# A change to a kernel

A Trainium2 kernel in raw Bass. Each change is traced through the code before it is run; then its result is given, and at the end why.

## The inputs

From the reference program:

~~~python
kernel_name = 'mk_cond_seq_d2_seqx_r2_47a4c6'
~~~

The reference program's inputs, by name, type and shape:

~~~text
x: float32 [8, 512, 512]
cond_2048: float32 [8, 1024]
mask_BxS_ik0: int32 [8, 512]
L0_cond_norm_scale: float32 [512]
L0_cond_norm_bias: float32 [512]
L0_cond_Wq: float32 [512, 512]
L0_cond_bq: float32 [512]
L0_cond_Wk: float32 [512, 512]
L0_cond_bk: float32 [512]
L0_cond_Wv: float32 [512, 512]
L0_cond_bv: float32 [512]
L0_cond_film_emb_W: float32 [1024, 1024]
L0_cond_film_emb_b: float32 [1024]
L0_cond_film_norm_scale: float32 [512]
L0_cond_film_norm_bias: float32 [512]
L0_cond_film_out_W: float32 [512, 512]
L0_cond_film_out_b: float32 [512]
L1_cond_ln1_g: float32 [512]
L1_cond_ln1_b: float32 [512]
L1_cond_Wqkv: float32 [512, 1536]
L1_cond_bqkv: float32 [1536]
L1_cond_Wproj: float32 [512, 512]
L1_cond_bproj: float32 [512]
L1_cond_W_ada: float32 [1024, 1536]
L1_cond_b_ada: float32 [1536]
L1_cond_W_in: float32 [512, 2048]
L1_cond_W_conv: float32 [1024, 1, 4]
L1_cond_b_conv: float32 [1024]
L1_cond_W_x: float32 [1024, 96]
L1_cond_W_dt: float32 [64, 1024]
L1_cond_b_dt: float32 [1024]
L1_cond_A_log: float32 [1024, 16]
L1_cond_D_param: float32 [1024]
L1_cond_W_out: float32 [1024, 512]
L1_cond_ln2_g: float32 [1024]
L1_cond_ln2_b: float32 [1024]
L1_cond_W_full: float32 [1024, 512]
L1_cond_b_full: float32 [512]
~~~

## The kernel

This version passes the check below. Parts that the changes do not touch are left out, as marked.

~~~python
from contextlib import ExitStack
import numpy as np
import concourse.bass as bass
from concourse import mybir
ALU = mybir.AluOpType
ACT = mybir.ActivationFunctionType
F32 = mybir.dt.float32
I32 = mybir.dt.int32
AX = mybir.AxisListType.X
P = 128
B, T, D, E = 8, 512, 512, 1024
TT, DC, EC = T // P, D // P, E // P
H0, DH0 = 16, 32
H1, DH1 = 8, 64
DI, N, RANK, TAPS = 1024, 16, 64, 4
IC = DI // P
XD = RANK + 2 * N
EPS = 1e-5
EXP_AND_LN = "natural_log_exp_and_others"
LN_NEAR_1 = "natural_log"
MASKED = -float(2 ** 100)
VECTORS = [
# ... lines 23 to 28 left out
COL, NCOL = {}, 0
# ... lines 30 to 33 left out
NCUR = VALID + TT
class Link:
    def __init__(self, eng, sem, per):
        self.eng, self.sem, self.per = eng, sem, per
    def begin(self, b, n=0):
        self.base, self.n = b * self.per, n
    def __call__(self, ins):
        ins.then_inc(self.sem, 1)
        self.n += 1
        self.eng.wait_ge(self.sem, self.base + self.n)
    def end(self):
        assert self.n == self.per, (self.n, self.per)
class Ring:
    def __init__(self, banks, full, emptied, uses):
        assert len(uses) % 2 == 0
        self.banks, self.full, self.emptied, self.uses = banks, full, emptied, uses
        self.names = [name for name, _ in uses]
    def bank(self, use):
        return self.banks[self.names.index(use) % 2]
    def at(self, b, use):
        return b * len(self.uses) + self.names.index(use) + 1
    def done(self, b, use):
        i = self.names.index(use)
        mine = [k for k, (_, e) in enumerate(self.uses) if e == self.uses[i][1]]
        return self.emptied[self.uses[i][1]], b * len(mine) + (mine.index(i) + 1)
    def wait_free(self, pe, b, use):
        i = self.names.index(use) - 2
        if i >= 0:
            pe.wait_ge(*self.done(b, self.names[i]))
        elif not (isinstance(b, int) and b == 0):
            mine = [k for k, (_, e) in enumerate(self.uses) if e == self.uses[i][1]]
            pe.wait_ge(self.emptied[self.uses[i][1]], b * len(mine) - (len(mine) - 1 - mine.index(len(self.uses) + i)))
def build(nc, a, out):
    ctx = ExitStack()
    with ctx:
        def sem(name, c=ctx):
            return c.enter_context(nc.semaphore(name))
        def sb(name, shape, dt=F32, c=ctx):
            return c.enter_context(nc.sbuf_tensor(name, shape, dt))
        x1_d = nc.dram_tensor("x1_d", (B, T, D), F32, kind="Internal").ap()
        xm_d = nc.dram_tensor("xm_d", (B, P, DC, T), F32, kind="Internal").ap()
        attn_d = nc.dram_tensor("attn_d", (B, T, D), F32, kind="Internal").ap()
        gate_d = nc.dram_tensor("gate_d", (B, D), F32, kind="Internal").ap()
        b_d = nc.dram_tensor("b_d", (B, N, T), F32, kind="Internal").ap()
        bank = [ctx.enter_context(nc.psum_tensor(f"bank{i}", [P, 512], F32)) for i in range(8)]
# ... lines 79 to 84 left out
        def col(name, c):
            return cols[:, COL[name] + c:COL[name] + c + 1]
        w_l0, w_l1 = sb("w_l0", [P, 4 * DC * D]), sb("w_l1", [P, 4 * DC * D])
        W, at = {}, 0
# ... lines 89 to 98 left out
        def load(eng, name):
            return eng.dma_start(W[name], a[name].rearrange("(c p) n -> p c n", p=P))
        with ExitStack() as early:
            X = sb("X", [P, TT, D], c=early)
# ... lines 103 to 105 left out
def setup(nc, a, bank, ident, cols, bq8, aneg, convw, per_batch, gate_d, X, load, arrived):
    ctx = ExitStack()
    with ctx:
        def sem(name):
            return ctx.enter_context(nc.semaphore(name))
        def sb(name, shape, dt=F32):
            return ctx.enter_context(nc.sbuf_tensor(name, shape, dt))
# ... lines 113 to 150 left out
            def _(pool):
                nc.gpsimd.memset(zeros[:], 0.0).then_inc(zeroed, 1)
                pool.wait_ge(zeroed, 1)
                nc.gpsimd.affine_select(out=ident[:], in_=zeros[:], compare_op=ALU.not_equal, fill=1.0, base=0,
                                        pattern=[[-1, P]], channel_multiplier=1).then_inc(ident_done, 1)
            @block.scalar
            def _(act):
                act.dma_start(aneg[:], a["L1_cond_A_log"].rearrange("(c p) n -> p c n", p=P)).then_inc(par_in, 16)
                act.dma_start(convw[:], a["L1_cond_W_conv"].rearrange("(c p) o k -> p c (o k)", p=P)).then_inc(par_in, 16)
                act.dma_start(wada[:], a["L1_cond_W_ada"].rearrange("(c p) n -> p c n", p=P)).then_inc(ada_in, 16)
                act.dma_start(ada_bias[:], a["L1_cond_b_ada"].rearrange("(o n) -> o n", o=1).to_broadcast([B, 3 * D])).then_inc(ada_in, 16)
                act.wait_ge(cond_in, 16)
                nc.scalar.activation(scond[:], cond[:], ACT.Silu).then_inc(silu_done, 1)
                act.wait_ge(par_in, 32)
                nc.scalar.activation(aneg[:], aneg[:], ACT.Exp).then_inc(a_exp, 1)
# ... lines 166 to 225 left out
def attend(nc, a, bank, ident, cols, col, bq8, per_batch, x1_d, xm_d, attn_d, X, W, load, arrived):
    ctx = ExitStack()
    with ctx:
        def sem(name):
            return ctx.enter_context(nc.semaphore(name))
        def sb(name, shape, dt=F32):
            return ctx.enter_context(nc.sbuf_tensor(name, shape, dt))
        wqkv, wproj = W["L1_cond_Wqkv"], W["L1_cond_Wproj"]
        bias = {k: sb(f"bias_{k}", [P, D]) for k in ("q", "v", "film", "v1", "proj")}
        H = sb("H", [P, TT, D])
        NT = sb("NT", [P, DC, T])
        KT = sb("KT", [P, DC, T])
        Q = sb("Q", [P, TT, D])
        QT = sb("QT", [P, DC, T])
        V = sb("V", [P, TT, D])
        ATT = sb("ATT", [P, DC, P])
# ... lines 242 to 248 left out
        XM = sb("XM", [P, DC, T])
        Q2, K2 = sb("Q2", [P, DC, T]), sb("K2", [P, DC, T])
        V2 = sb("V2", [P, TT, D])
        PR = sb("PR", [P, 2, TT, T])
        PT = sb("PT", [P, TT, T])
# ... lines 254 to 278 left out
        O_V, O_PV, O_P = 0, 4, 12
# ... lines 280 to 284 left out
        SLOTS = 1 + H1 * TT
        def l0_alone(l0, n):
            for g in range(SLOTS):
                l0(n, g)
# ... lines 289 to 291 left out
                def load_mask(n):
                    sp.wait_ge(mbias_done, n)
                    sp.dma_start(mask[:], a["mask_BxS_ik0"][bass.ds(n, 1), :].to_broadcast([P, T])).then_inc(mask_in, 16)
                def load_x(n):
                    stored, normed = sp.to_reg(n * 16), sp.to_reg(n * TT)
                    sp.wait_ge(x1_out, stored)
                    sp.wait_ge(x1hat, normed)
                    sp.dma_start(X[:], a["x"][n].rearrange("(t p) d -> p t d", p=P)).then_inc(x_in, 16)
                def store_l0(n):
                    sp.wait_ge(m1_done, n * M1 + M1)
                    sp.dma_start(x1_d[n].rearrange("(t p) d -> p t d", p=P), X[:]).then_inc(x1_out, 16)
                    sp.wait_ge(t1_done, n * T1 + T1)
                    sp.dma_start(xm_d[n], XM[:]).then_inc(xm_out, 16)
                def store_l1(b):
                    sp.wait_ge(o_done, b * O + O)
                    sp.dma_start(attn_d[b].rearrange("(t p) d -> p t d", p=P), H2[:]).then_inc(attn_out, 16)
# ... lines 308 to 343 left out
                def inv_std(n, i):
                    act.wait_ge(ln_var, n * 3 + i + 1)
                    nc.scalar.activation(rt[:], veps[:], ACT.Ln).then_inc(ln_ln, 1)
                    act.wait_ge(ln_ln, n * 3 + i + 1)
                    nc.scalar.activation(rs[:], rt[:], ACT.Exp, scale=-0.5).then_inc(ln_r0, 1)
# ... lines 349 to 399 left out
                    def probabilities(h, t):
                        act.wait_ge(smax, b * SC + h * TT + t + 1)
                        if h >= 2 and t == 0:
                            act.wait_ge(pt_full, b * PTN + (h - 1) * TT)
                        nc.scalar.activation(PR[:, h % 2, t, :], sc_bank[t % 2][:], ACT.Exp, bias=nsmax[:, h % 2, t:t + 1],
                                             accum_out=rsum[:, h, t:t + 1]).then_inc(pexp, 1)
# ... lines 406 to 427 left out
                def variance(src):
                    for t in range(TT):
                        last = nc.vector.bn_stats(stats[:, t, :], src[:, t, :])
                    link0(last)
                    nc.vector.memset(spare[:], 0.0)
                    for t in range(TT):
                        last = nc.vector.bn_aggr(mv[:, t, :], stats[:, t, :])
                    link0(last)
                    nc.vector.tensor_scalar(veps[:], mv[:, :, 1], EPS, None, ALU.add).then_inc(ln_var, 1)
                def norm(n, i, src, dst, ready):
                    dve.wait_ge(ln_r0, n * 3 + i + 1)
                    link0(nc.vector.tensor_tensor(rt[:], rs[:], rs[:], ALU.mult))
                    link0(nc.vector.scalar_tensor_tensor(out=rt[:], in0=rt[:], scalar=-0.5, in1=veps[:], op0=ALU.mult, op1=ALU.mult))
                    link0(nc.vector.scalar_tensor_tensor(out=rs[:], in0=rt[:], scalar=1.5, in1=rs[:], op0=ALU.add, op1=ALU.mult))
                    for t in range(TT):
                        nc.vector.tensor_scalar(dst[:, t, :], src[:, t, :], mv[:, t, 0:1], rs[:, t:t + 1],
                                                ALU.subtract, ALU.mult).then_inc(ready, 1)
                def l0_begin(n):
                    link0.begin(n)
                    dve.wait_ge(x_in, n * 16 + 16)
                    variance(X)
                    dve.wait_ge(t1_full, n * T1)
                    norm(n, 0, X, H, xhat)
# ... lines 451 to 521 left out
                    def score_max(h, t):
                        dve.wait_ge(sc_full, b * SC + h * TT + t + 1)
                        nc.vector.tensor_reduce(nsmax[:, h % 2, t:t + 1], sc_bank[t % 2][:], AX, ALU.max, negate=True).then_inc(smax, 1)
                    def head_out(h):
                        dve.wait_ge(pexp, b * SC + (h + 1) * TT)
                        link1(nc.vector.reciprocal(rrec[:, h, :], rsum[:, h, :]))
                        dve.wait_ge(o_full, b * O + O_PV + h + 1)
                        nc.vector.tensor_tensor(H2[:, :, h * DH1:(h + 1) * DH1],
                                                o_bank[:, 0:TT * DH1].rearrange("p (t d) -> p t d", d=DH1),
                                                rrec[:, h, :].unsqueeze(2).to_broadcast([P, TT, DH1]), ALU.mult).then_inc(o_done, 1)
# ... lines 532 to 563 left out
                def turn(dst, src, c):
                    for t in range(TT):
                        last = nc.tensor.transpose(dst[:, t * P:(t + 1) * P], src[:, t, c * P:(c + 1) * P], ident[:])
                    return last
                def product(dst, lhs, rhs):
                    for c in range(DC):
                        last = nc.tensor.matmul(dst[:], lhs(c), rhs(c), start=(c == 0), stop=(c == DC - 1))
                    return last
                def l0(n, g):
                    def m1_free(i):
                        pe.wait_ge(m1_done, n * M1 + max(i - 1, 0))
                    def turns(i):
                        pe.wait_ge(t1_done, n * T1 + i)
                    def t1_free(i):
                        pe.wait_ge(t1_done, n * T1 + max(i - 1, 0))
# ... lines 579 to 660 left out
                    def scores(h, t):
                        pe.wait_ge(pexp, b * SC + max(h * TT + t - 1, 0))
                        s = slice(h % 2 * DH1, h % 2 * DH1 + DH1)
                        nc.tensor.matmul(sc_bank[t % 2][:], Q2[s, h // 2, t * P:(t + 1) * P], K2[s, h // 2, :],
                                         start=True, stop=True).then_inc(sc_full, 1)
# ... lines 666 to 707 left out
def mix(nc, a, out, bank, ident, col, aneg, convw, x1_d, xm_d, attn_d, gate_d, b_d, W, load, arrived):
    ctx = ExitStack()
    with ctx:
        def sem(name):
            return ctx.enter_context(nc.semaphore(name))
        def sb(name, shape, dt=F32):
            return ctx.enter_context(nc.sbuf_tensor(name, shape, dt))
        HC, UC = IC // 2, IC // 4
        UNITS = 2 * N
        TURNED = (N + 1) * TT
        w_io, w_out, w_full = W["L1_cond_W_in"], W["L1_cond_W_out"], W["L1_cond_W_full"]
        w_x = sb("w_x", [P, IC, XD])
        w_dt = sb("w_dt", [RANK, DI])
        bias_full = sb("bias_full", [P, D])
        gate = sb("gate", [P, D])
        XM = sb("XM2", [P, DC, T])
        U = sb("U", [P, IC, T])
        G = sb("G", [P, IC, T])
        ZS = sb("ZS", [P, HC, T])
        delta = sb("delta", [P, IC, T])
        DU = sb("DU", [P, IC, T])
        brep = sb("brep", [P, 2, T])
        dA = sb("dA", [P, 2, UC, T])
        HS = sb("HS", [P, 2, HC, T])
        acc = sb("acc", [P, TT, HC * P])
        comb = sb("comb", [P, 2, 2 * D])
        e_abs, lnw = sb("e_abs", [P, T]), sb("lnw", [P, T])
        xdbl = sb("xdbl", [XD, T])
        C = sb("C", [P, TT, N])
# ... lines 737 to 740 left out
        attn_in, x1_in, out_done, brep_in = ([sem(f"{k}{i}") for i in range(2)] for k in ("attn_in", "x1_in", "out_done", "brep_in"))
        b_out = sem("b_out")
        conv0, conv_done, u_done = sem("conv0"), sem("conv_done"), sem("u_done")
        sp_abs, sp_exp, sp_w, sp_ln, du_done = sem("sp_abs"), sem("sp_exp"), sem("sp_w"), sem("sp_ln"), sem("du_done")
        zeroed, ud_done, g_done = sem("zeroed"), sem("ud_done"), sem("g_done")
        dA_done, scanned, dbu_done = sem("dA_done"), sem("scanned"), sem("dbu_done")
        yt_full, acc_done = sem("yt_full"), sem("acc_done")
        ln_var, ln_ln, ln_r0, chat = sem("ln2_var"), sem("ln2_ln"), sem("ln2_r0"), sem("chat")
        silu_done, out_ready = sem("silu2_done"), sem("out_ready")
        own_front, own_delta, own_tail = sem("front_dve"), sem("delta_dve"), sem("tail_dve")
        y_bank = bank[0:4]
        S_O, S_NORM, S_CT, S_F, S_OUT, EVERY = 2, 3, 4, 6, 7, 3
        S_DELTA1 = {1: 4, 4: 5, 7: 6, 10: 7}
        S_Z0, S_Z1 = {3: (0, 1), 13: (2, 3)}, {1: (4, 5), 2: (6, 7)}
        S_XR, S_XD = {4: (0, 1), 5: (2, 3), 6: (4, 5), 7: (6, 7)}, 9
        S_SILU_U = {7: (0, 1, 2, 3), 9: (4, 5, 6, 7)}
        S_DELTA0 = {10: 0, 11: 1, 12: 2, 13: 3}
        FRONT = range(min(S_XR), max(S_DELTA0) + 2)
        def s_out(t):
            return min(S_OUT + EVERY * t, N - 1)
        fv = Ring(bank[4:6], sem("fv_full"), {"act": sem("fv_act"), "dve": sem("fv_dve")},
                  [(f"xr{c}", "act") for c in range(IC)] + [("xd", "dve")] + [(f"dt{c}", "act") for c in range(4)] + [("C", "dve")]
                  + [(k, "act") for k in ("dt4", "z0", "z1", "dt5", "dt6", "dt7", "z2", "z3", "z4", "z5", "z6", "z7")])
        ta = Ring(bank[6:8], sem("ta_full"), {"act": sem("ta_act"), "dve": sem("ta_dve")},
                  [("o0", "dve"), ("c0a", "act"), ("c0b", "act"), ("o1", "dve"), ("f0", "dve"), ("c1a", "act"), ("c1b", "act"),
                   ("o2", "dve"), ("f1", "dve"), ("c2a", "act"), ("c2b", "act"), ("o3", "dve"), ("f2", "dve"), ("c3a", "act"),
                   ("c3b", "act"), ("f3", "dve")])
        def first(j):
            return isinstance(j, int) and j == 0
        with nc.Block() as block:
            @block.sync
            def _(sp):
                def load_xm(n):
                    sp.dma_start(XM[:], xm_d[n]).then_inc(xm_in, 16)
                def store_b(n):
                    sp.wait_ge(*fv.done(n, "xd"))
                    sp.dma_start(b_d[n], xdbl[RANK:RANK + N, :]).then_inc(b_out, 16)
                def load_row(j, b, n, new_batch):
                    used = None if first(j) and n < 2 else sp.to_reg(j * UNITS + 2 * n - 2)
                    if new_batch:
                        stored = sp.to_reg((b + 1) * 16)
                        sp.wait_ge(b_out, stored)
                    if used is not None:
                        sp.wait_ge(dbu_done, used)
                    sp.dma_start(brep[:, n % 2, :], b_d[b, n:n + 1, :].to_broadcast([P, T])).then_inc(brep_in[n % 2], 16)
                def load_attn(p, t):
                    sp.dma_start(comb[:, t % 2, D:2 * D], attn_d[p, t * P:(t + 1) * P, :]).then_inc(attn_in[t % 2], 16)
                def tail(p, g):
                    if g == 0:
                        sp.wait_ge(out_ready, p * TT)
                        sp.dma_start(gate[:], gate_d[bass.ds(p, 1), :].to_broadcast([P, D])).then_inc(gate_in, 16)
                        for t in range(2):
                            load_attn(p, t)
                    for t in range(TT):
                        if g == S_CT + EVERY * t:
                            sp.wait_ge(ta.full, ta.at(p, f"c{t}b"))
                            sp.dma_start(comb[:, t % 2, D:2 * D], x1_d[p, t * P:(t + 1) * P, :]).then_inc(x1_in[t % 2], 16)
                    for t in range(TT):
                        if g == s_out(t):
                            sp.wait_ge(out_ready, p * TT + t + 1)
                            sp.dma_start(out[p, t * P:(t + 1) * P, :], comb[:, t % 2, 0:D]).then_inc(out_done[t % 2], 16)
                            if t + 2 < TT:
                                load_attn(p, t + 2)
                def half0(b, p):
                    for g in range(N):
                        load_row(b * 2 + (g + 2) // N, b, (g + 2) % N, False)
                        if p is not None:
                            tail(p, g)
                def half1(b, n):
                    for g in range(N):
                        if g + 2 < N:
                            load_row(b * 2 + 1, b, g + 2, False)
                        elif n is not None:
                            load_row(n * 2, n, g + 2 - N, True)
                        if n is not None and g == max(S_Z1):
                            sp.wait_ge(fv.full, fv.at(b, "z7"))
                            load_xm(n)
                        if n is not None and g == S_XD:
                            store_b(n)
# ... lines 820 to 835 left out
            def _(pool):
                def half(j):
                    for n in range(N):
                        for s in range(2):
# ... lines 840 to 848 left out
                            nc.gpsimd.tensor_tensor(HS[:, n % 2, s * UC:(s + 1) * UC], DU[:, c:c + UC, :], brep[:, n % 2, :].unsqueeze(1).to_broadcast([P, UC, T]),
                                                    ALU.mult).then_inc(dbu_done, 1)
                def chunk(j, s):
                    return q * HC + s * UC
# ... lines 853 to 862 left out
            def _(act):
                def decay(j, q, n):
                    if n == 0:
                        act.wait_ge(du_done, j * HC + HC)
                    for s in range(2):
                        if not (first(j) and n == 0):
                            act.wait_ge(scanned, j * UNITS + 2 * n + s - 1)
                        for i in range(UC):
                            c = q * HC + s * UC + i
                            last = nc.scalar.activation(dA[:, s, i, 1:T], delta[:, c, 1:T], ACT.Exp, scale=aneg[:, c, n:n + 1])
                        last.then_inc(dA_done, 1)
                def softplus(n, c):
                    act.wait_ge(fv.full, fv.at(n, f"dt{c}"))
                    act.wait_ge(du_done, n * IC + c)
                    x, b_dt = fv.bank(f"dt{c}"), col("L1_cond_b_dt", c)
                    nc.scalar.activation(e_abs[:], x[:], ACT.Abs, bias=b_dt).then_inc(sp_abs, 1)
                    halves = 2 * n - 1 if c < HC else 2 * n
                    if not first(n):
                        act.wait_ge(dA_done, halves * UNITS)
                    nc.scalar.activation(delta[:, c, :], x[:], ACT.Relu, bias=b_dt).then_inc(fv.emptied["act"], 1)
                    act.wait_ge(sp_abs, n * IC + c + 1)
                    nc.scalar.activation(e_abs[:], e_abs[:], ACT.Exp, scale=-1.0).then_inc(sp_exp, 1)
                    act.wait_ge(sp_exp, n * IC + c + 1)
                    if not first(n):
                        act.wait_ge(dbu_done, halves * UNITS)
                    nc.scalar.activation(DU[:, c, :], e_abs[:], ACT.Identity, bias=1.0).then_inc(sp_w, 1)
                    act.preload_act_table_set(LN_NEAR_1)
                    nc.scalar.activation(lnw[:], e_abs[:], ACT.Ln, bias=1.0).then_inc(sp_ln, 1)
                    act.preload_act_table_set(EXP_AND_LN)
                def silu_z(b, c):
                    if c < HC:
                        act.wait_ge(g_done, b * IC)
                    else:
                        act.wait_ge(g_done, b * IC + (c - HC + 1))
                    act.wait_ge(fv.full, fv.at(b, f"z{c}"))
                    nc.scalar.activation(ZS[:, c % HC, :], fv.bank(f"z{c}")[:], ACT.Silu).then_inc(fv.emptied["act"], 1)
                def front(n, g):
                    if g in S_SILU_U:
                        for c in S_SILU_U[g]:
                            act.wait_ge(conv_done, n * IC + c + 1)
                            nc.scalar.activation(U[:, c, :], U[:, c, :], ACT.Silu).then_inc(u_done, 1)
                        act.preload_act_table_set(EXP_AND_LN)
                    if g - 1 in S_XR:
                        for c in S_XR[g - 1]:
                            if c == 0 and not first(n):
                                act.wait_ge(du_done, n * IC)
                                act.wait_ge(acc_done, (n * 2 - 1) * TURNED)
                            if c == HC and not first(n):
                                act.wait_ge(ud_done, n * HC)
                            act.wait_ge(fv.full, fv.at(n, f"xr{c}"))
                            if c < HC and not first(n):
                                act.wait_ge(dbu_done, (2 * n - 1) * UNITS)
                            if c >= HC:
                                act.wait_ge(conv_done, n * IC + c - HC + 1)
                            nc.scalar.activation(U[:, c, :], fv.bank(f"xr{c}")[:], ACT.Identity, scale=convw[:, c, TAPS - 1:TAPS],
                                                 bias=col("L1_cond_b_conv", c)).then_inc(conv0, 1)
                            nc.scalar.activation(DU[:, c % HC, :], fv.bank(f"xr{c}")[:], ACT.Identity).then_inc(fv.emptied["act"], 1)
                    if g - 1 in S_DELTA0:
                        softplus(n, S_DELTA0[g - 1])
                def tail(p, g):
                    for t in range(TT):
                        if g == S_NORM + EVERY * t:
                            act.wait_ge(ln_var, p * TT + t + 1)
                            nc.scalar.activation(rt[:, t:t + 1], veps[:, t:t + 1], ACT.Ln).then_inc(ln_ln, 1)
                            act.wait_ge(ln_ln, p * TT + t + 1)
                            nc.scalar.activation(rs[:, t:t + 1], rt[:, t:t + 1], ACT.Exp, scale=-0.5).then_inc(ln_r0, 1)
                        if g == S_CT + 1 + EVERY * t:
                            for k in range(2):
                                use = f"c{t}{'ab'[k]}"
                                act.wait_ge(ta.full, ta.at(p, use))
                                for i in range(DC):
                                    c = k * DC + i
                                    last = nc.scalar.activation(G[:, c, t * P:(t + 1) * P], ta.bank(use)[:, i * P:(i + 1) * P], ACT.Identity,
                                                                scale=col("L1_cond_ln2_g", c), bias=col("L1_cond_ln2_b", c))
                                last.then_inc(ta.emptied["act"], 1)
                    for t in range(TT):
                        if g == s_out(t):
                            act.wait_ge(*ta.done(p, f"f{t}"))
                            nc.scalar.activation(comb[:, t % 2, 0:D], comb[:, t % 2, 0:D], ACT.Silu).then_inc(silu_done, 1)
                            if g - 1 not in S_Z0:
                                act.preload_act_table_set(EXP_AND_LN)
                def half0(b, p):
                    for g in range(N):
                        if g + 1 < N:
                            decay(b * 2, 0, g + 1)
                        else:
                            decay(b * 2 + 1, 1, 0)
                        if p is not None:
                            tail(p, g)
                        if g - 1 in S_DELTA1:
                            softplus(b, S_DELTA1[g - 1])
                        for c in S_Z0.get(g - 1, ()):
                            silu_z(b, c)
                        if g - 1 in S_Z0:
                            act.preload_act_table_set(EXP_AND_LN)
                def half1(b, n):
                    act.preload_act_table_set(EXP_AND_LN)
                    for g in range(N):
                        if g + 1 < N:
                            decay(b * 2 + 1, 1, g + 1)
                        elif n is not None:
                            decay(n * 2, 0, 0)
                        if g == 0:
                            act.wait_ge(ta.full, b * len(ta.uses))
                            for c in range(HC, IC):
                                nc.scalar.activation(G[:, c, :], U[:, c, :], ACT.Identity, scale=col("L1_cond_D_param", c)).then_inc(ud_done, 1)
                        for c in S_Z1.get(g - 1, ()):
                            silu_z(b, c)
                        if g - 1 in S_Z1:
                            act.preload_act_table_set(EXP_AND_LN)
# ... lines 973 to 987 left out
            def _(dve):
# ... lines 989 to 991 left out
                def scan(j, n, s):
                    u = j * UNITS + 2 * n + s
                    dve.wait_ge(dA_done, u + 1)
                    dve.wait_ge(dbu_done, u + 1)
                    h = HS[:, n % 2, s * UC:(s + 1) * UC].rearrange("p i t -> p (i t)")
                    nc.vector.tensor_tensor_scan(h, dA[:, s].rearrange("p i t -> p (i t)"), h, 0.0, ALU.mult, ALU.add).then_inc(scanned, 1)
                def add(j, n):
                    for t in range(TT):
                        dve.wait_ge(yt_full, j * TURNED + n * TT + t + 1)
                        if n == 0:
                            nc.vector.tensor_scalar(acc[:, t, :], y_bank[t][:], C[:, t, n:n + 1], None, ALU.mult).then_inc(acc_done, 1)
                        else:
                            nc.vector.scalar_tensor_tensor(out=acc[:, t, :], in0=y_bank[t][:], scalar=C[:, t, n:n + 1], in1=acc[:, t, :],
                                                           op0=ALU.mult, op1=ALU.add).then_inc(acc_done, 1)
                def total(j, b, q):
                    for i in range(HC):
                        dve.wait_ge(yt_full, j * TURNED + N * TT + i + 1)
                        if q == 0:
                            nc.vector.scalar_tensor_tensor(out=G[:, i, :], in0=U[:, i, :], scalar=col("L1_cond_D_param", i),
                                                           in1=y_bank[i][:], op0=ALU.mult, op1=ALU.add).then_inc(acc_done, 1)
                        else:
                            dve.wait_ge(ud_done, b * HC + i + 1)
                            nc.vector.tensor_tensor(G[:, HC + i, :], y_bank[i][:], G[:, HC + i, :], ALU.add).then_inc(acc_done, 1)
                def gated(j, b, q):
                    for i in range(HC):
                        c = q * HC + i
                        dve.wait_ge(acc_done, j * TURNED + N * TT + i + 1)
                        dve.wait_ge(*fv.done(b, f"z{c}"))
                        nc.vector.tensor_tensor(G[:, c, :], G[:, c, :], ZS[:, i, :], ALU.mult).then_inc(g_done, 1)
                def finish_delta(n, c):
                    dve.wait_ge(sp_w, n * IC + c + 1)
                    link_delta(nc.vector.scalar_tensor_tensor(out=DU[:, c, :], in0=DU[:, c, :], scalar=1.0, in1=e_abs[:],
                                                              op0=ALU.subtract, op1=ALU.subtract))
                    dve.wait_ge(sp_ln, n * IC + c + 1)
                    link_delta(nc.vector.tensor_tensor(lnw[:], lnw[:], DU[:, c, :], ALU.subtract))
                    dve.wait_ge(*fv.done(n, f"dt{c}"))
                    link_delta(nc.vector.tensor_tensor(delta[:, c, :], lnw[:], delta[:, c, :], ALU.add))
                    nc.vector.tensor_tensor(DU[:, c, :], delta[:, c, :], U[:, c, :], ALU.mult).then_inc(du_done, 1)
                def front(n, g):
                    if g == min(S_XR):
                        link_front.begin(n)
                        link_delta.begin(n)
                    for c in S_XR.get(g - 1, ()):
                        dve.wait_ge(conv0, n * IC + c + 1)
                        dve.wait_ge(*fv.done(n, f"xr{c}"))
                        for k in range(TAPS - 1):
                            lag = TAPS - 1 - k
# ... lines 1039 to 1044 left out
                    if g == S_XD:
                        dve.wait_ge(fv.full, fv.at(n, "xd"))
                        dve.wait_ge(b_out, n * 16)
                        nc.vector.tensor_copy(xdbl[:], fv.bank("xd")[0:XD, :]).then_inc(fv.emptied["dve"], 1)
                    if g - 1 in S_DELTA0:
                        finish_delta(n, S_DELTA0[g - 1])
                def copy_C(b):
                    dve.wait_ge(fv.full, fv.at(b, "C"))
                    nc.vector.tensor_copy(C[:], fv.bank("C")[:, 0:TT * XD].rearrange("p (t x) -> p t x", x=XD)[:, :, RANK + N:XD]).then_inc(
                        fv.emptied["dve"], 1)
                    dve.wait_ge(*fv.done(b, "C"))
                def tail(p, g):
                    if g == 0:
                        link_tail.begin(p)
                        dve.wait_ge(gate_in, p * 16 + 16)
                    for t in range(TT):
                        tile = comb[:, t % 2, :]
                        if g == S_O + EVERY * t:
                            dve.wait_ge(ta.full, ta.at(p, f"o{t}"))
                            dve.wait_ge(out_done[t % 2], (p * (TT // 2) + t // 2) * 16)
                            nc.vector.tensor_copy(tile[:, 0:D], ta.bank(f"o{t}")[:]).then_inc(ta.emptied["dve"], 1)
                            dve.wait_ge(attn_in[t % 2], (p * (TT // 2) + t // 2) * 16 + 16)
                            nc.vector.bn_stats(stats[:, t, 1, :], tile[:, D:2 * D])
                            dve.wait_ge(*ta.done(p, f"o{t}"))
                            link_tail(nc.vector.bn_stats(stats[:, t, 0, :], tile[:, 0:D]))
                            nc.vector.memset(spare[:], 0.0)
                            link_tail(nc.vector.bn_aggr(mv[:, t, :], stats[:, t].rearrange("p s k -> p (s k)")))
                            nc.vector.tensor_scalar(veps[:, t:t + 1], mv[:, t, 1:2], EPS, None, ALU.add).then_inc(ln_var, 1)
                        if g == S_NORM + EVERY * t:
                            r, x, v = rs[:, t:t + 1], rt[:, t:t + 1], veps[:, t:t + 1]
                            dve.wait_ge(ln_r0, p * TT + t + 1)
                            link_tail(nc.vector.tensor_tensor(x, r, r, ALU.mult))
                            link_tail(nc.vector.scalar_tensor_tensor(out=x, in0=x, scalar=-0.5, in1=v, op0=ALU.mult, op1=ALU.mult))
                            link_tail(nc.vector.scalar_tensor_tensor(out=r, in0=x, scalar=1.5, in1=r, op0=ALU.add, op1=ALU.mult))
                            nc.vector.tensor_scalar(tile, tile, mv[:, t, 0:1], r, ALU.subtract, ALU.mult).then_inc(chat, 1)
                        if g == S_F + EVERY * t:
                            dve.wait_ge(ta.full, ta.at(p, f"f{t}"))
                            nc.vector.tensor_tensor(tile[:, 0:D], ta.bank(f"f{t}")[:], bias_full[:], ALU.add).then_inc(ta.emptied["dve"], 1)
                    for t in range(TT):
                        if g == s_out(t):
                            tile = comb[:, t % 2, :]
                            dve.wait_ge(silu_done, p * TT + t + 1)
                            link_tail(nc.vector.tensor_tensor(tile[:, 0:D], tile[:, 0:D], gate[:], ALU.mult))
                            dve.wait_ge(x1_in[t % 2], (p * (TT // 2) + t // 2) * 16 + 16)
                            nc.vector.tensor_tensor(tile[:, 0:D], tile[:, 0:D], tile[:, D:2 * D], ALU.add).then_inc(out_ready, 1)
                            if t == TT - 1:
                                link_tail.end()
                def half0(b, p):
# ... lines 1093 to 1095 left out
                    for g in range(N):
                        for s in range(2):
                            if g + 1 < N:
                                scan(b * 2, g + 1, s)
                            else:
                                scan(b * 2 + 1, 0, s)
                        add(b * 2, g)
                        if g == min(S_DELTA1):
                            link_delta.begin(b, 3 * HC)
                        if g - 1 in S_DELTA1:
                            finish_delta(b, S_DELTA1[g - 1])
                        if p is not None:
                            if g == 0:
# ... lines 1109 to 1111 left out
                def half1(b, n):
                    total(b * 2, b, 0)
                    for g in range(N):
                        for s in range(2):
                            if g + 1 < N:
                                scan(b * 2 + 1, g + 1, s)
                            elif n is not None:
                                scan(n * 2, 0, s)
                        add(b * 2 + 1, g)
                        if g == 0:
                            gated(b * 2, b, 0)
                        if n is not None:
                            front(n, g)
                for s in range(2):
                    nc.vector.memset(dA[:, s, :, 0:1], 0.0).then_inc(zeroed, 1)
# ... lines 1127 to 1142 left out
            def _(pe):
                def product(dst, lhs, rhs, chunks, of):
                    for c in chunks:
                        last = nc.tensor.matmul(dst, lhs(c), rhs(c), start=(c == 0), stop=(c == of - 1))
                    return last
                def turn(j, n):
                    pe.wait_ge(scanned, j * UNITS + 2 * n + 2)
                    for t in range(TT):
                        if n:
                            pe.wait_ge(acc_done, j * TURNED + (n - 1) * TT + t + 1)
                        elif not first(j):
                            pe.wait_ge(acc_done, j * TURNED - HC + t + 1)
                        for i in range(HC):
                            last = nc.tensor.transpose(y_bank[t][:, i * P:(i + 1) * P], HS[:, n % 2, i, t * P:(t + 1) * P], ident[:])
                        last.then_inc(yt_full, 1)
                def total(j):
                    pe.wait_ge(acc_done, j * TURNED + N * TT)
                    for i in range(HC):
                        for t in range(TT):
                            last = nc.tensor.transpose(y_bank[i][:, t * P:(t + 1) * P], acc[:, t, i * P:(i + 1) * P], ident[:])
                        last.then_inc(yt_full, 1)
                def z(b, c):
                    fv.wait_free(pe, b, f"z{c}")
                    product(fv.bank(f"z{c}")[:], lambda k: w_io[:, k, DI + c * P:DI + (c + 1) * P], lambda k: XM[:, k, :],
                            range(DC), DC).then_inc(fv.full, 1)
                def dt(n, c):
                    fv.wait_free(pe, n, f"dt{c}")
                    nc.tensor.matmul(fv.bank(f"dt{c}")[:], w_dt[:, c * P:(c + 1) * P], xdbl[0:RANK, :], start=True, stop=True).then_inc(fv.full, 1)
                def turn_C(b):
                    fv.wait_free(pe, b, "C")
                    for t in range(TT):
                        last = nc.tensor.transpose(fv.bank("C")[:, t * XD:(t + 1) * XD], xdbl[:, t * P:(t + 1) * P], ident[0:XD, 0:XD])
                    last.then_inc(fv.full, 1)
                def front(n, g):
                    for c in S_XR.get(g, ()):
# ... lines 1178 to 1180 left out
                        product(fv.bank(f"xr{c}")[:], lambda k: w_io[:, k, c * P:(c + 1) * P], lambda k: XM[:, k, :],
                                range(DC), DC).then_inc(fv.full, 1)
                    if g == S_XD:
                        pe.wait_ge(u_done, (n + 1) * IC)
                        fv.wait_free(pe, n, "xd")
                        product(fv.bank("xd")[0:XD, :], lambda k: w_x[:, k, :], lambda k: U[:, k, :], range(IC), IC).then_inc(fv.full, 1)
                    if g in S_DELTA0:
                        if S_DELTA0[g] == 0:
                            pe.wait_ge(*fv.done(n, "xd"))
                        dt(n, S_DELTA0[g])
                def tail(p, g):
                    for t in range(TT):
                        if g == S_CT + EVERY * t:
                            pe.wait_ge(chat, p * TT + t + 1)
                            for k in range(2):
                                use = f"c{t}{'ab'[k]}"
                                ta.wait_free(pe, p, use)
                                for i in range(DC):
                                    c = k * DC + i
                                    last = nc.tensor.transpose(ta.bank(use)[:, i * P:(i + 1) * P], comb[:, t % 2, c * P:(c + 1) * P], ident[:])
                                last.then_inc(ta.full, 1)
                    for t in range(TT):
                        if g == S_O + EVERY * t:
                            if t == 0:
                                pe.wait_ge(g_done, (p + 1) * IC)
                            ta.wait_free(pe, p, f"o{t}")
                            product(ta.bank(f"o{t}")[:], lambda c: G[:, c, t * P:(t + 1) * P], lambda c: w_out[:, c, :],
                                    range(IC), IC).then_inc(ta.full, 1)
                        if g == S_F + EVERY * t:
                            ta.wait_free(pe, p, f"f{t}")
                            for k in range(2):
                                pe.wait_ge(*ta.done(p, f"c{t}{'ab'[k]}"))
                                last = product(ta.bank(f"f{t}")[:], lambda c: G[:, c, t * P:(t + 1) * P], lambda c: w_full[:, c, :],
                                               range(k * DC, (k + 1) * DC), 2 * DC)
                            last.then_inc(ta.full, 1)
                def half0(b, p):
                    turn_C(b)
                    if p is not None:
                        total(b * 2 - 1)
                    for g in range(N):
                        turn(b * 2, g)
                        if p is not None:
                            tail(p, g)
                        if g in S_DELTA1:
                            dt(b, S_DELTA1[g])
                        for c in S_Z0.get(g, ()):
                            z(b, c)
                def half1(b, n):
                    total(b * 2)
                    for g in range(N):
                        turn(b * 2 + 1, g)
                        for c in S_Z1.get(g, ()):
                            z(b, c)
                        if n is not None:
                            front(n, g)
# ... lines 1236 to 1249 left out
_INS = ["x", "cond_2048", "mask_BxS_ik0"] + ["L0_cond_" + k for k in (
# ... lines 1251 to 1253 left out
def kernel(**inputs):
# ... lines 1255 to 1260 left out
    for name in _INS:
        v = _np.ascontiguousarray(inputs[name])
        arrays[f"in_{name}"] = v
        aps[name] = nc.dram_tensor(f"in_{name}", v.shape, _mybir.dt.from_np(v.dtype), kind="ExternalInput").ap()
    out = nc.dram_tensor("out", (B, T, D), F32, kind="ExternalOutput").ap()
# ... lines 1266 to 1269 left out
~~~

## The check

Each version is built for the chip and then run in the instruction-level simulator with its race detector on. The run must end, and the outputs must be finite and agree with the reference within bounds. A version can fail by a data race, a semaphore race, a deadlock, NaN or inf, wrong values, a read of memory that it has not written, or a refusal by the build. The simulator fills memory that was never written with NaN and refuses most reads of bytes that still belong to an earlier tile.

## Change 1, to the kernel above

~~~diff
--- before.py
+++ after.py
@@ -762,8 +762,8 @@
                   [(f"xr{c}", "act") for c in range(IC)] + [("xd", "dve")] + [(f"dt{c}", "act") for c in range(4)] + [("C", "dve")]
                   + [(k, "act") for k in ("dt4", "z0", "z1", "dt5", "dt6", "dt7", "z2", "z3", "z4", "z5", "z6", "z7")])
         ta = Ring(bank[6:8], sem("ta_full"), {"act": sem("ta_act"), "dve": sem("ta_dve")},
-                  [("o0", "dve"), ("c0a", "act"), ("c0b", "act"), ("o1", "dve"), ("f0", "dve"), ("c1a", "act"), ("c1b", "act"),
-                   ("o2", "dve"), ("f1", "dve"), ("c2a", "act"), ("c2b", "act"), ("o3", "dve"), ("f2", "dve"), ("c3a", "act"),
+                  [("o0", "act"), ("c0a", "act"), ("c0b", "act"), ("o1", "act"), ("f0", "dve"), ("c1a", "act"), ("c1b", "act"),
+                   ("o2", "act"), ("f1", "dve"), ("c2a", "act"), ("c2b", "act"), ("o3", "act"), ("f2", "dve"), ("c3a", "act"),
                    ("c3b", "act"), ("f3", "dve")])
         def first(j):
             return isinstance(j, int) and j == 0
@@ -889,6 +889,11 @@
                     act.preload_act_table_set(LN_NEAR_1)
                     nc.scalar.activation(lnw[:], e_abs[:], ACT.Ln, bias=1.0).then_inc(sp_ln, 1)
                     act.preload_act_table_set(EXP_AND_LN)
+                def set_sum(j, b):
+                    act.wait_ge(*fv.done(b, "C"))
+                    for t in range(TT):
+                        act.wait_ge(yt_full, j * TURNED + t + 1)
+                        nc.scalar.activation(acc[:, t, :], y_bank[t][:], ACT.Identity, scale=C[:, t, 0:1]).then_inc(acc_done, 1)
                 def silu_z(b, c):
                     if c < HC:
                         act.wait_ge(g_done, b * IC)
@@ -921,6 +926,10 @@
                         softplus(n, S_DELTA0[g - 1])
                 def tail(p, g):
                     for t in range(TT):
+                        if g == S_O + EVERY * t:
+                            act.wait_ge(out_done[t % 2], (p * (TT // 2) + t // 2) * 16)
+                            act.wait_ge(ta.full, ta.at(p, f"o{t}"))
+                            nc.scalar.activation(comb[:, t % 2, 0:D], ta.bank(f"o{t}")[:], ACT.Identity).then_inc(ta.emptied["act"], 1)
                         if g == S_NORM + EVERY * t:
                             act.wait_ge(ln_var, p * TT + t + 1)
                             nc.scalar.activation(rt[:, t:t + 1], veps[:, t:t + 1], ACT.Ln).then_inc(ln_ln, 1)
@@ -947,6 +956,8 @@
                             decay(b * 2, 0, g + 1)
                         else:
                             decay(b * 2 + 1, 1, 0)
+                        if g == 0:
+                            set_sum(b * 2, b)
                         if p is not None:
                             tail(p, g)
                         if g - 1 in S_DELTA1:
@@ -963,6 +974,7 @@
                         elif n is not None:
                             decay(n * 2, 0, 0)
                         if g == 0:
+                            set_sum(b * 2 + 1, b)
                             act.wait_ge(ta.full, b * len(ta.uses))
                             for c in range(HC, IC):
                                 nc.scalar.activation(G[:, c, :], U[:, c, :], ACT.Identity, scale=col("L1_cond_D_param", c)).then_inc(ud_done, 1)
@@ -998,11 +1010,8 @@
                 def add(j, n):
                     for t in range(TT):
                         dve.wait_ge(yt_full, j * TURNED + n * TT + t + 1)
-                        if n == 0:
-                            nc.vector.tensor_scalar(acc[:, t, :], y_bank[t][:], C[:, t, n:n + 1], None, ALU.mult).then_inc(acc_done, 1)
-                        else:
-                            nc.vector.scalar_tensor_tensor(out=acc[:, t, :], in0=y_bank[t][:], scalar=C[:, t, n:n + 1], in1=acc[:, t, :],
-                                                           op0=ALU.mult, op1=ALU.add).then_inc(acc_done, 1)
+                        nc.vector.scalar_tensor_tensor(out=acc[:, t, :], in0=y_bank[t][:], scalar=C[:, t, n:n + 1], in1=acc[:, t, :],
+                                                       op0=ALU.mult, op1=ALU.add).then_inc(acc_done, 1)
                 def total(j, b, q):
                     for i in range(HC):
                         dve.wait_ge(yt_full, j * TURNED + N * TT + i + 1)
@@ -1060,9 +1069,6 @@
                     for t in range(TT):
                         tile = comb[:, t % 2, :]
                         if g == S_O + EVERY * t:
-                            dve.wait_ge(ta.full, ta.at(p, f"o{t}"))
-                            dve.wait_ge(out_done[t % 2], (p * (TT // 2) + t // 2) * 16)
-                            nc.vector.tensor_copy(tile[:, 0:D], ta.bank(f"o{t}")[:]).then_inc(ta.emptied["dve"], 1)
                             dve.wait_ge(attn_in[t % 2], (p * (TT // 2) + t // 2) * 16 + 16)
                             nc.vector.bn_stats(stats[:, t, 1, :], tile[:, D:2 * D])
                             dve.wait_ge(*ta.done(p, f"o{t}"))
@@ -1099,7 +1105,8 @@
                                 scan(b * 2, g + 1, s)
                             else:
                                 scan(b * 2 + 1, 0, s)
-                        add(b * 2, g)
+                        if g:
+                            add(b * 2, g)
                         if g == min(S_DELTA1):
                             link_delta.begin(b, 3 * HC)
                         if g - 1 in S_DELTA1:
@@ -1117,7 +1124,8 @@
                                 scan(b * 2 + 1, g + 1, s)
                             elif n is not None:
                                 scan(n * 2, 0, s)
-                        add(b * 2 + 1, g)
+                        if g:
+                            add(b * 2 + 1, g)
                         if g == 0:
                             gated(b * 2, b, 0)
                         if n is not None:
~~~

### Trace

1. The hunks, in order.
- `ta` ring: uses `o0..o3` change drainer from "dve" to "act", which alters the counts of `ta_act` and `ta_dve` on banks 6 and 7.
- New ACT function `set_sum(j, b)`: reads `y_bank[t]` (banks 0 to 3) and `C`, writes `acc`, increments `acc_done`.
- ACT `tail`: a copy from the `o{t}` bank into `comb[:, t % 2, 0:D]`, with waits on `out_done` and `ta.full`.
- ACT `half0` and `half1`: `set_sum` is called at `g == 0`, after `decay`.
- DVE `add`: the `n == 0` branch is gone.
- DVE `tail`: the copy and its two waits (`ta.full`, `out_done`) are gone.
- DVE `half0` and `half1`: `add` is called only for `g` nonzero.

2. Ring counts. The act uses of `ta` are now o0, c0a, c0b, o1, c1a, c1b, o2, c2a, c2b, o3, c3a, c3b, which is 12. The dve uses are f0..f3, which is 4. ACT emits o at g = 2, 5, 8, 11 and c at g = 5, 8, 11, 14. At g = 5 the t = 0 pass emits c0a and c0b, then t = 1 emits o1, so the order is the list's. Every wait goes through `done` or `wait_free`, and both recompute from the list. The list has 16 uses still, so `ta.at` is unchanged. Counts agree.

3. The moved copy. The removed waits were `ta.full` at `o{t}` and `out_done`; both stand before the new ACT copy. Is `tile[:, 0:D]` read by DVE too early? `dve.wait_ge(*ta.done(p, f"o{t}"))` precedes its `bn_stats` over 0:D and now names `ta_act`. The bn_stats over D:2D needs only `attn_in`, which stays. For t = 2 the value is (2p+1)*16, the store of t = 0, issued by SP at g = 7; ACT reaches it at g = 8 after the silu of g = 7. No cycle shows there. ACT may read PSUM and write SBUF, so the operands are legal.

4. First read of `acc`. Does `add(j, 1)` read it after ACT wrote it? PE `turn(j, 1)` waits `acc_done` at j*68 + t + 1 before its increment of `yt_full`. In addition DVE at g = 1 first runs `scan(j, 2, s)`, which waits on `dA_done` from `decay` at ACT's g = 1. That decay stands behind `set_sum` on ACT, whose queue the Trainium skill (PSUM, engine vs sequencer instructions) calls strict FIFO. With j = 0, `acc_done` is at 4 from ACT before DVE adds 5 to 8. On this side the two engines' increments are kept apart by the scan.

5. Overwriting `acc`. `set_sum(j)` at t waits `yt_full` at j*68 + t + 1. PE's `total(j-1)` transposes, the last readers of `acc`, precede `turn(j, 0)` on PE, and the same skill page has matmuls complete in program order. The old contents are finished with.

6. Now the other side: `acc_done` between `total` on DVE and `set_sum` on ACT. TURNED = 17*4 = 68. Take j = 0 into j = 1, b = 0. Through `add(0, 15)` the count is 64. DVE `total(0, 0, 0)` at the start of `half1` gives 65, 66, 67, 68 for i = 0..3, each after reading `y_bank[i]`. PE `total(0)` raises `yt_full` to 65..68, then `turn(1, 0)` runs.

7. PE in `turn(1, 0)`: `pe.wait_ge(acc_done, j * TURNED - HC + t + 1)` gives 65, 66, 67, 68 for t = 0..3. With 65 met by DVE i = 0, PE refills bank 0 and raises `yt_full` to 69. Before the change the next increment of `acc_done` could only be DVE's i = 1, since `add(1, 0)` stood behind `total` on DVE. Now `set_sum(1, 0)` with t = 0 waits for `yt_full` >= 69, writes `acc[:, 0, :]` and increments `acc_done`. Can that happen while DVE's i = 1 is still open?

8. What holds ACT back before `set_sum(1, 0)`? In `half1` at g = 0, `decay(1, 1, 1)` waits `scanned` at 32 + 2 + 0 - 1 = 33 and 34. Those are `scan(1, 0, 0)` and `scan(1, 0, 1)`, issued in DVE's `half0` at g = 15, before `total`. Then comes `act.wait_ge(*fv.done(b, "C"))`, met by `copy_C(0)`, which must precede every use of C by batch 0's adds. Then `yt_full` at 69, which needs PE's wait for 65 only. None of these depends on DVE's i = 1, 2 or 3. The scan that closed step 4, `scan(1, 1, s)`, comes after `total` on DVE, and its decay is already issued ahead of `set_sum`; it orders nothing here.

9. So with DVE i = 0 done (65) and ACT t = 0 done, the count reaches 66 without DVE i = 1. PE's wait for 66 may then pass, and PE transposes into `y_bank[1]` while DVE `total` may still read it. The wait for 66 can be met by either of two unordered increments. The second one is met again: 67 and 68 may be filled the same way.

10. `gated(0, 0, 0)` on DVE waits `acc_done` at 65 + i before reading `G[:, i, :]`. Its wait for 68 can likewise be met by 65, 66, 67 and one increment of ACT, so it no longer proves `total`'s last write has landed. It does come after `scan(1, 1, s)` on DVE, but a semaphore wait is what the Trainium skill asks for on a same-engine read after write.

11. Would timing hide this? A DVE `total` step over 512 fp32 elements is likely shorter than PE's four transposes plus an ACT op, so values may come out right. The race detector is on, though, and the ordering is absent on any schedule. At the `half0` boundary for b > 0 the position of `total` against `copy_C` lies in left-out lines; the finding does not need it.

12. Ranking. No deadlock, build refusal or unwritten read was found, and the ring renumbering is consistent. The fault is `acc_done` now being incremented by two engines, with `total` of j = 0 and `set_sum` of j = 1 unordered, and waits for 66..68 ambiguous. The bank overwrite of step 9 is its consequence, so a data race report is the second possibility. The forecast is a semaphore race at the first entry into `half1`.

Verdict before the run: it fails with a semaphore race (chance of passing: 6 in 100).

### Result

The version failed with a semaphore race.

~~~text
SemaphoreRace: Activation (I-4831) increments semaphore 191:acc_done from 68 to 69 and is not ordered after PE (I-8317)'s wait for it >= 66, which can be met by DVE (I-6176) (incremented it to 66) and also by this update: on hardware the wait may pass after either.
~~~

## Trying a fix

Steps 7 to 9 found this fault: PE's wait for 66 is `turn(1, 0)` at t = 1, DVE (I-6176) is `total(0, 0, 0)` at i = 1, and Activation's 68 to 69 is `set_sum(1, 0)`'s first increment, which nothing orders after `total`.

~~~diff
--- before.py
+++ after.py
@@ -891,4 +891,5 @@
                     act.preload_act_table_set(EXP_AND_LN)
                 def set_sum(j, b):
+                    act.wait_ge(acc_done, j * TURNED)
                     act.wait_ge(*fv.done(b, "C"))
                     for t in range(TT):
~~~

The new wait puts every ACT increment of half j after all 68 j increments before it, so waits for 65 to 68 count only DVE's; both halves are covered. No cycle shows: `total` needs PE, and for q = 1 the `ud_done` of an earlier `half1`. The semaphore's counts stay the same. DVE's return at `add(j, 1)` rests on the decay behind `set_sum`. The left-out `half0` lines and that handover are the remaining risk. Chance of passing: 88 in 100.

The patched version passed the check.

The run confirms that ordering `set_sum` behind the previous `total` lets the check pass; it was not run on a chip. The patch cures the fault: both engines still count on `acc_done`, in a fixed order. It gives up the overlap of `set_sum` with the rest of `total`. In the failing version PE's wait for 65 orders ACT's first increment after i = 0 of `total`, and nothing orders it after i = 1 to 3. At the entry into `half0` DVE's call of `total` lies in left-out lines, so for that handover the patch rests on the run and not on the printed code.

## Why change 1 failed

The rule comes from the message: a wait must not be satisfiable by an increment that is ordered neither after the wait nor after the increments that the wait counted.

Before the change every printed `acc_done` increment was on DVE, and `add(1, 0)` was issued behind `total(0, 0, 0)`.

On a chip, nothing in the failing version stops PE refilling `y_bank[1]` while `total` reads it. The Trainium skill's PSUM page describes such a same-bank overlap as a collision with wrong data. Timing may often hide it; not run.

The trace in hindsight. The forecast was right, by the real cause; steps 7 to 9 decided it. Step 10 is too strong in "a semaphore wait is what the Trainium skill asks for on a same-engine read after write": the Vector page says the semaphore or one intervening DVE op each removed the stale read, and two `scan` calls intervene, though the same page adds that AWS's compiler treats such a read as needing a semaphore. The lost meaning of that wait is real. Step 8 is false in "The scan that closed step 4, `scan(1, 1, s)`": step 4 rests on `scan(j, 2, s)`, here `scan(1, 2, s)`, whose decay stands behind `set_sum`. Both scans come after `total` on DVE, but ACT waits for neither before `set_sum(1, 0)`, so neither holds ACT back until `total` is done, and the step's conclusion stands. Step 8's placing of `copy_C` rests on left-out lines, and step 11's duration is a guess. The bank overwrite that steps 9 and 12 name is closed in the patched version, where only DVE can supply the values 65 to 68. The result settles that the checker reports the semaphore race first.

To carry over. When a change moves some increments of a counted semaphore to another engine, check at each handover between the two producers that the new producer's first increment is ordered after every wait still due to the old one, or after the increments which that wait counts; here the end of `total` mattered, not only the start of `add`.
